# A change to a kernel

A Trainium2 kernel in Tile for eight cores. Each change is traced through the code before it is run; then its result is given, and at the end why.

## The inputs

From the reference program:

~~~python
kernel_name = 'mk_macaron_d1_jaxref_r4_55c593'
_drawn_inputs = setup_float32
def setup_float32(seed: int=0):
    np.random.seed(seed)
    _w = jnp.asarray
    def _L0_attn_setup():
        import jax, jax.numpy as jnp
        import numpy as np
        B, L, D = (4, 512, 512)
        E, N, DT, DC = (1024, 16, 128, 4)
        EPS = 1e-05
        key = jax.random.key(0)
        ks = jax.random.split(key, 12)
        s = lambda k, shape, scale: jax.random.normal(k, shape, jnp.float32) * scale
        return {'x': jax.random.normal(ks[0], (B, L, D), jnp.float32), 'norm_w': jnp.ones((D,), jnp.float32), 'W_skip': s(ks[1], (E, D), 0.02), 'W_in': s(ks[2], (E, D), 0.02), 'conv_w': s(ks[3], (E, 1, DC), 0.1), 'conv_b': jnp.zeros((E,), jnp.float32), 'Wd1': s(ks[4], (DT, E), 0.02), 'Wd2': s(ks[5], (E, DT), 0.02), 'bd2': jnp.zeros((E,), jnp.float32), 'WB': s(ks[6], (N, E), 0.02), 'WC': s(ks[7], (N, E), 0.02), 'A_log': s(ks[8], (E, N), 0.5), 'W_D': jnp.ones((E,), jnp.float32), 'W_out': s(ks[9], (D, E), 0.02)}
    _L0_attn_in = _L0_attn_setup()
    def _L0_ffn_setup():
        import jax, jax.numpy as jnp
        import numpy as np
        def _sparsify_2to4(h):
            B, S, I = h.shape
            g = h.reshape(B, S, I // 4, 4)
            a = jnp.abs(g)
            _, idx = jax.lax.top_k(a, 2)
            pos = jnp.arange(4)
            mask = (pos == idx[..., 0:1]) | (pos == idx[..., 1:2])
            return (g * mask.astype(g.dtype)).reshape(B, S, I)
        key = jax.random.key(0)
        k1, k2, k3, k4 = jax.random.split(key, 4)
        B, S, H, I = (4, 512, 512, 2048)
        x = jax.random.normal(k1, (B, S, H), dtype=jnp.float32)
        w_gate = jax.random.normal(k2, (H, I), dtype=jnp.float32) / np.sqrt(H)
        w_up = jax.random.normal(k3, (H, I), dtype=jnp.float32) / np.sqrt(H)
        w_down = jax.random.normal(k4, (I, H), dtype=jnp.float32) / np.sqrt(I)
        return {'x': x, 'w_gate': w_gate, 'w_up': w_up, 'w_down': w_down}
    _L0_ffn_in = _L0_ffn_setup()
    _d = {'L0_attn_x': _L0_attn_in['x'], 'L0_attn_norm_w': _L0_attn_in['norm_w'], 'L0_attn_W_skip': _L0_attn_in['W_skip'], 'L0_attn_W_in': _L0_attn_in['W_in'], 'L0_attn_conv_w': _L0_attn_in['conv_w'], 'L0_attn_conv_b': _L0_attn_in['conv_b'], 'L0_attn_Wd1': _L0_attn_in['Wd1'], 'L0_attn_Wd2': _L0_attn_in['Wd2'], 'L0_attn_bd2': _L0_attn_in['bd2'], 'L0_attn_WB': _L0_attn_in['WB'], 'L0_attn_WC': _L0_attn_in['WC'], 'L0_attn_A_log': _L0_attn_in['A_log'], 'L0_attn_W_D': _L0_attn_in['W_D'], 'L0_attn_W_out': _L0_attn_in['W_out'], 'L0_ffn_w_gate': _L0_ffn_in['w_gate'], 'L0_ffn_w_up': _L0_ffn_in['w_up'], 'L0_ffn_w_down': _L0_ffn_in['w_down']}
    _x0 = _d['L0_attn_x']
    _d['L0_attn_x'] = jax.random.normal(jax.random.fold_in(jax.random.key(0), 1), (8, 512, 512), dtype=_x0.dtype)
    del _x0
    return _d
def setup_float32(seed=0):
    import zlib
    import numpy as np
    out = dict(_drawn_inputs(seed))
    spreads = {'L0_attn_norm_w': (1.0, 0.2),
     'L0_attn_conv_b': (0.0, 0.1),
     'L0_attn_bd2': (0.0, 0.1),
     'L0_attn_W_D': (1.0, 0.2)}
    factors = {}
    for name, (base, spread) in spreads.items():
        noise = np.random.default_rng([zlib.crc32(name.encode()), seed]).standard_normal(out[name].shape)
        drawn = base * np.exp(spread * noise) if base else spread * noise
        out[name] = jnp.asarray(drawn.astype(out[name].dtype))
    for name, factor in factors.items():
        out[name] = (out[name] * factor).astype(out[name].dtype)
    return out
def setup_inputs():
    return {k: jnp.asarray(v).astype(jnp.bfloat16) for k, v in setup_float32(0).items()}
~~~

## The kernel

This version passes the check below. Parts that the changes do not touch are left out, as marked.

~~~python
import contextlib
import concourse.bass as bass
import concourse.tile as tile
from concourse import mybir
A = mybir.AluOpType
F = mybir.ActivationFunctionType
BF = mybir.dt.bfloat16
F32 = mybir.dt.float32
F16 = mybir.dt.float16
U16 = mybir.dt.uint16
ENG = mybir.EngineType
P = 128
L, D, I, E, N, DT = 512, 512, 2048, 1024, 16, 128
H = L // 2
ET = E // P
HS = 16.0
EPS = 1e-5
NG = 4
S = H + 2
RESET = 1e25
def input_shard_spec():
    return {"L0_attn_x": (("core_a", "core_b", "hbm"), None, None)}
def kernel(tc, ins, outs):
# ... lines 24 to 26 left out
    with (
# ... lines 28 to 32 left out
        tc.tile_pool(name="scr", bufs=1, space=bass.MemoryType.DRAM) as dp,
        tc.manual_schedule(engines={ENG.PE, ENG.Activation, ENG.DVE, ENG.Pool, ENG.SP}),
    ):
        ep0 = early.enter_context(tc.sbuf_pool(name="early0", bufs=1, side="right", reuse_waits="tile"))
        x_sb = ep0.tile([P, 4, D], BF, name="x_sb")
# ... lines 38 to 40 left out
        negA = cp.tile([P, ET, N], F32, name="negA")
        alog = cp.tile([P, ET, N], BF, name="alog")
        with nc.allow_non_contiguous_dma(reason="small parameter"):
            nc.scalar.dma_start(out=alog[:], in_=ins["L0_attn_A_log"].rearrange("(t p) n -> p t n", p=P))
        tiny = cp.tile([P, 4], F32, name="tiny")
# ... lines 46 to 48 left out
        ident = cp.tile([P, P], BF, name="ident")
# ... lines 50 to 54 left out
        mhalf = cp.tile([P, 1], F32, name="mhalf")
        nc.gpsimd.memset(mhalf[:], -0.5)
        ones16 = cp.tile([N, P], BF, name="ones16")
        nc.gpsimd.memset(ones16[:], 1.0)
        wg = [(wp if g < 3 else ep0).tile([P, 4, 512], BF, name=f"wg{g}") for g in range(4)]
        wu = [(wp if g < 3 else ep0).tile([P, 4, 512], BF, name=f"wu{g}") for g in range(4)]
        wd = ep0.tile([P, 4, 4, D], BF, name="wd")
# ... lines 62 to 67 left out
        def params(name, shape, src):
            raw = cp.tile([P, *shape], BF, name=name + "_r")
            with nc.allow_non_contiguous_dma(reason="small parameter"):
                nc.sync.dma_start(out=raw[:], in_=src)
            t = cp.tile([P, *shape], F32, name=name)
            praw[name] = (t, raw)
            return t
# ... lines 75 to 82 left out
        WskT = ep0.tile([P, 4, E], BF, name="WskT")
        xT2 = ep0.tile([P, 4, L], BF, name="xT2")
        ep = early.enter_context(tc.sbuf_pool(name="early", bufs=1, side="right", reuse_waits="tile"))
        WinT = ep.tile([P, 4, E], BF, name="WinT")
        dgc = ep.tile([P, ET, 4, P], BF, name="dgc")
        WoT = wp.tile([P, ET, D], BF, name="WoT")
        Wd1T = ep.tile([P, ET, DT], BF, name="Wd1T")
        Wd2T = ep.tile([P, E], BF, name="Wd2T")
        WBCT = ep.tile([P, ET + 3, 2 * N], BF, name="WBCT")
        dgD = wp.tile([P, ET, P], BF, name="dgD")
# ... lines 93 to 105 left out
        x1 = rp.tile([P, 4, D], F32, name="x1")
        PT = {}
        for i in range(2):
            PT[6 + i] = pp.tile([P, 512], F32, name=f"B{i}")
        def wides(pool, pre, n):
            for i in range(n):
                PT[f"w{i}"] = pool.tile([P, 4, H], F32, name=f"{pre}w{i}")
        def banks(pool, pre, ids):
            for i in ids:
                PT[i] = pool.tile([P, 512], F32, name=f"{pre}b{i}")
        def wide(i):
            return PT[f"w{i}"][:]
        def bank(i):
            return PT[i][:]
        def ln_stats(src, sp, m, eps, tiles=None):
            if tiles:
                mv, r, ve, st = tiles
            else:
                mv = sp.tile([P, 2], F32, name="mv", tag="mv", bufs=4)
                r = sp.tile([P, 1], F32, name="r", tag="r", bufs=4)
                ve = sp.tile([P, 1], F32, name="ve", tag="ve", bufs=4)
                st = sp.tile([P, 6], F32, name="st", tag="st", bufs=4)
# ... lines 128 to 132 left out
        def ln_apply(src, dst, m, mvr):
            mv, r = (t if isinstance(t, bass.AP) else t[:] for t in mvr)
            nc.vector.tensor_scalar(dst[:, m, :], src[:, m, :], mv[:, 0:1], r, A.subtract, A.mult)
        def pe_transpose(xln, b, m, strided):
            pt = bank(b).bitcast(BF)[:, 0 : 4 * P].rearrange("p (k c) -> p k c", k=4)
            for k in range(4):
                src = xln[:, m, k::4] if strided else xln[:, m, k * P : (k + 1) * P]
                nc.tensor.transpose(pt[:, k, :], src, ident[:])
            return pt
        def evac(pt, xT, m):
            nc.vector.tensor_copy(xT[:, :, m * P : (m + 1) * P], pt)
# ... lines 144 to 158 left out
        def gu_post(fp, pts, hs, g, c0, w, fast, direct=False):
            pg, pu = pts
            def tl(name, n, dt):
                return fp.tile([P, n, H], dt, name=name, tag=name, bufs=2)[:, :, 0:w]
# ... lines 163 to 187 left out
            (nc.vector if fast else nc.gpsimd).tensor_tensor(hs[g][:, :, c0 : c0 + w], h, mask, op=A.mult)
        def gu(fp, xT, hs, g, c0, w, fast=False):
            gu_post(fp, gu_mm(xT, g, c0, w), hs, g, c0, w, fast)
        def down_mm(wd, hs, m, b, gs):
            po = bank(b)
            for g in gs:
                for kk in range(4):
                    nc.tensor.matmul(
                        po, hs[g][:, kk, m * P : (m + 1) * P], wd[:, g, kk, :],
                        start=g == 0 and kk == 0, stop=g == 3 and kk == 3, skip_group_check=True,
                    )
            return po
        ALL = range(4)
        f1ps = contextlib.ExitStack()
        with tc.sbuf_pool(name="f1", bufs=1, reuse_waits="tile") as fp:
            p6 = f1ps.enter_context(tc.psum_pool(name="psf1", bufs=1, reuse_waits="tile"))
            wides(p6, "f", 3)
            warm = fp.tile([P, 512], BF, name="warm")
            nc.vector.memset(warm[:], 0.0)
            for i in range(10):
                nc.tensor.matmul(bank(6), warm[:, 0:P], warm[:], start=True, stop=True)
            xln = fp.tile([P, 4, D], BF, name="xln")
            xT = fp.tile([P, 4, L], BF, name="xT")
            hs = [fp.tile([P, 4, L], F16, name=f"hs{g}") for g in range(4)]
            def ln_half(hf):
                ms = (2 * hf, 2 * hf + 1)
                mvs = [ln_stats(x_sb, fp, m, EPS) for m in ms]
                for m, mvr in zip(ms, mvs):
                    ln_apply(x_sb, xln, m, mvr)
            def tr_half(hf):
                for m in (2 * hf, 2 * hf + 1):
                    evac(pe_transpose(xln, 6 + (m + 1) % 2, m, True), xT, m)
# ... lines 220 to 223 left out
            tr_half(1)
            nc.vector.tensor_scalar(negA[:], negA[:], -1.0, -1e-22, A.mult, A.min)
            def mk_dgc(t):
                nc.gpsimd.tensor_tensor(
                    dgc[:, t], ident[:].unsqueeze(1).to_broadcast([P, 4, P]),
                    praw["convw"][1][:, t, :].unsqueeze(2).to_broadcast([P, 4, P]), op=A.mult,
                )
            for g in ALL:
                pts = gu_mm(xT, g, 0, H) if g else pts0
                if g == 2:
                    for t, raw in praw.values():
                        nc.gpsimd.tensor_copy(t[:], raw[:])
                    nc.gpsimd.tensor_scalar(normw[:], normw[:], (1.0 + EPS) ** -0.5, None, A.mult)
                if g >= 2:
                    for t in range(2 * (g - 2), 2 * (g - 1)):
                        mk_dgc(t)
                gu_post(fp, pts, hs, g, 0, H, False)
            for g in ALL:
                pts = gu_mm(xT, g, H, H)
                if g < 3:
                    for t in range(4 + g, 5 + g if g < 2 else 8):
                        mk_dgc(t)
                for W in (WinT, WskT):
                    nc.vector.tensor_scalar(W[:, g, :], W[:, g, :], normw[:, g : g + 1], None, A.mult)
                gu_post(fp, pts, hs, g, H, H, g == 3)
            xln2 = fp.tile([P, 4, D], BF, name="xln2")
            E2 = EPS * EPS / (1.0 + EPS)
            def evac_x1(m, po):
                nc.vector.scalar_tensor_tensor(x1[:, m, :], po, 0.5 * HS, x_sb[:, m, :], A.mult, A.add)
            po = [None] * 4
            po[0] = down_mm(wd, hs, 0, 6, ALL)
            evac_x1(0, po[0])
# ... lines 256 to 263 left out
            def ubank(t):
                return bank(0 if t == 4 else 2 + t % 4)
            def proj(t, cs):
                for k in range(4):
                    nc.tensor.matmul(
                        ubank(t)[:, cs], WinT[:, k, t * P : (t + 1) * P], xT2[:, k, cs],
                        start=k == 0, stop=k == 3, skip_group_check=True,
                    )
            po[2] = down_mm(wd, hs, 2, 0, ALL)
            ln_apply(x1, xln2, 1, mv1)
            evac(pe_transpose(xln2, 6, 0, False), xT2, 0)
            evac_x1(2, po[2])
            mv2 = ln_stats(x1, fp, 2, E2)
            evac(pe_transpose(xln2, 7, 1, False), xT2, 1)
            ln_apply(x1, xln2, 2, mv2)
            down_mm(wd, hs, 3, 1, range(3))
            evac(pe_transpose(xln2, 6, 2, False), xT2, 2)
            po[3] = down_mm(wd, hs, 3, 1, [3])
            evac_x1(3, po[3])
            mv3 = ln_stats(x1, fp, 3, E2)
            ln_apply(x1, xln2, 3, mv3)
            for t in range(4):
                proj(t, slice(0, 3 * P))
            pt3 = pe_transpose(xln2, 7, 3, False)
            proj(4, slice(0, 3 * P))
            evac(pt3, xT2, 3)
            for t in range(4):
                proj(t, slice(3 * P, L))
            nc.gpsimd.tensor_tensor(
                dgD[:], ident[:].unsqueeze(1).to_broadcast([P, ET, P]),
                praw["wD"][1][:].unsqueeze(2).to_broadcast([P, ET, P]), op=A.mult,
            )
        with tc.sbuf_pool(name="mam", bufs=1, reuse_waits="tile") as mp:
            u = mp.tile([P, ET, L], BF, name="u")
            gt = mp.tile([P, ET, L], BF, name="gt")
            dgB = mp.tile([P, 2, N, P], BF, name="dgB")
            dgC = mp.tile([P, 2, 2, N, P], BF, name="dgC")
            dgE = mp.tile([P, 2, N - NG, P], BF, name="dgE")
            Bbc = mp.tile([P, NG, H], BF, name="Bbc")
            Cbc = mp.tile([P, NG, 2, H], BF, name="Cbc")
            cbb = mp.tile([P, H], BF, name="cbb")
            dl = mp.tile([P, ET, 3, S], BF, name="dl")
            du = mp.tile([P, ET, L], BF, name="du")
            bt = mp.tile([P, 6, 2 * N, 2], BF, name="bt")
            nc.gpsimd.memset(dl[:, :, 0, H:], 0.0)
            nc.gpsimd.memset(dl[:, :, 2, 1:2], RESET)
            dut, vt = {}, {}
            C2 = mp.tile([N, H], BF, name="C2")
            cbs = mp.tile([N, H], BF, name="cbs")
            def diags(dst, src, n):
                nc.vector.tensor_tensor(
                    dst.rearrange("p n (c w) -> p n c w", w=2),
                    ident[:].rearrange("p (c w) -> p c w", w=2).unsqueeze(1).to_broadcast([P, n, P // 2, 2]),
                    src.unsqueeze(2).to_broadcast([P, n, P // 2, 2]), op=A.mult,
                )
            def mk_dgB(n0, n):
                for lb in range(2):
                    diags(dgB[:, lb, n0 : n0 + n, :], bt[:, 2 + lb, n0 : n0 + n, :], n)
            def pool_dgC(a_, lb):
                for n0 in range(0, N, NG):
                    nc.gpsimd.tensor_tensor(
                        dgC[:, a_, lb, n0 : n0 + NG, :], ident[:].unsqueeze(1).to_broadcast([P, NG, P]),
                        bt[:, (2 if a_ else 4) + lb, N + n0 : N + n0 + NG, 0:1].to_broadcast([P, NG, P]), op=A.mult,
                    )
            def mk_dgE(lb):
                diags(dgE[:, lb], bt[:, lb, NG:N, :], N - NG)
            def mk_dgC(a_, lb):
                diags(dgC[:, a_, lb], bt[:, (2 if a_ else 4) + lb, N:, :], N)
            def s_tr(t):
                dut[t] = mp.tile([P, 2, P], BF, name="duT", tag="duT", bufs=5)
                nc.sync.dma_start_transpose(out=dut[t][:], in_=du[:, t, H:])
            def s_v(t):
                vt[t] = mp.tile([P, H], BF, name="v", tag="v", bufs=2)
                nc.gpsimd.tensor_tensor(vt[t][:], du[:, t, 0:H], cbb[:], op=A.mult)
            with tc.sbuf_pool(name="m1", bufs=1, reuse_waits="tile") as sp:
                p1 = bank(0)
                pBCw = bank(1)
                pBC = pBCw[0 : 2 * N, :]
                ups = {}
                def conv(t):
                    up = ups[t]
                    last = t == ET - 1
                    pet = (3, 1) if last else (1,) if t >= 5 else ()
                    pc = bank(6 + t % 2).rearrange("p (a k) -> p a k", a=2)
                    taps = [(0, 2, 1, 1), (0, 0, 1, 0), (1, 2, 0, 2), (1, 0, 0, 1)]
                    for c in pet:
                        nc.tensor.matmul(
                            pc, dgc[:, t, c, :], up[:, :, (c + 1) // 2 : (c + 1) // 2 + H],
                            start=c == pet[0], stop=False, skip_group_check=True,
                        )
                    for i, (oh, c, ih, off) in enumerate(taps):
                        nc.tensor.matmul(
                            pc[:, oh, :], dgc[:, t, c, :], up[:, ih, off : off + H],
                            start=i == 0 and not pet, stop=i == len(taps) - 1, skip_group_check=True,
                        )
                    src = pc
                    if not last:
                        src = sp.tile([P, 2, H], F32, name="cu", tag="cu", bufs=2)[:]
                        nc.vector.scalar_tensor_tensor(src, up[:, :, 2:], convw[:, t, 3:4], pc, A.mult, A.add)
                        if not pet:
                            nc.vector.scalar_tensor_tensor(src, up[:, :, 1 : 1 + H], convw[:, t, 1:2], src, A.mult, A.add)
                    nc.scalar.activation(
                        u[:, t, :].rearrange("p (a k) -> p a k", a=2), src, F.Silu, bias=convb[:, t : t + 1]
                    )
                def acc(t):
                    st, sp_ = t == 0, t == ET - 1
                    nc.tensor.matmul(p1, Wd1T[:, t, :], u[:, t, :], start=st, stop=sp_, skip_group_check=True)
                    nc.tensor.matmul(pBCw, WBCT[:, t : t + 4, :].rearrange("p t n -> p (t n)"), u[:, t, :], start=st, stop=sp_, skip_group_check=True)
                def evac_up(t):
                    up = ups[t] = sp.tile([P, 2, H + 2], BF, name="up", tag="up", bufs=5)
                    nc.gpsimd.memset(up[:, :, 0:2], 0.0)
                    nc.scalar.copy(up[:, :, 2:], ubank(t).rearrange("p (a k) -> p a k", a=2))
# ... lines 376 to 388 left out
                BC = sp.tile([2 * N, L], BF, name="BC")
                d1 = sp.tile([P, L], BF, name="d1")
# ... lines 391 to 393 left out
                scr = dp.tile([2 * N, L], BF, name="scr")
                nc.sync.dma_start(out=scr[:], in_=BC[:])
                nc.sync.dma_start(out=C2[:], in_=scr[N:, 0:H])
                def ld_B(dst, n0):
                    nc.sync.dma_start(out=dst, in_=scr[n0 : n0 + NG, 0:H].unsqueeze(0).to_broadcast([P, NG, H]))
                ld_B(Bbc[:], 0)
                def ld_C(dst, n0):
                    for a_, c0 in ((1, H), (0, 1)):
                        nc.sync.dma_start(
                            out=dst[:, :, a_, :],
                            in_=scr[N + n0 : N + n0 + NG, c0 : c0 + H].unsqueeze(0).to_broadcast([P, NG, H]),
                        )
                ld_C(Cbc, N - NG)
                def sbank(t):
                    return 2 + t % 4 if t < 6 else t
                def skip_mm(i):
                    t, k = i // 4, i % 4
                    nc.tensor.matmul(
                        bank(sbank(t)), WskT[:, k, t * P : (t + 1) * P], xT2[:, k, :],
                        start=k == 0, stop=k == 3, skip_group_check=True,
                    )
                    if k == 3 and t < 6:
                        nc.vector.tensor_copy(gt[:, t, :], bank(sbank(t)))
                def dview(t):
                    flat = dl[:, t].rearrange("p a s -> p (a s)")
                    return flat[:, 0 : 2 * (S + 1)].rearrange("p (a s) -> p a s", s=S + 1)[:, :, 0:H]
                def delta(t):
                    pd = bank(6 + t % 2)
                    nc.tensor.matmul(pd, Wd2T[:, t * P : (t + 1) * P], d1[:], start=True, stop=True, skip_group_check=True)
                    nc.scalar.activation(
                        dview(t), pd.rearrange("p (a k) -> p a k", a=2), F.Softplus, bias=bd2[:, t : t + 1]
                    )
                def dsum(t):
                    nc.gpsimd.tensor_tensor(dl[:, t, 2, 2 : H + 1], dl[:, t, 0, 1:H], dl[:, t, 1, 2 : H + 1], op=A.add)
                def dmul(t):
                    (nc.gpsimd if t else nc.vector).tensor_tensor(
                        du[:, t, :].rearrange("p (a k) -> p a k", a=2), dview(t),
                        u[:, t, :].rearrange("p (a k) -> p a k", a=2), op=A.mult,
                    )
                def skips(n):
                    pos[0] = min(4 * ET, pos[0] + n)
                    for i in range(pos[0] - n, pos[0]):
                        skip_mm(i)
                pos = [0]
                skips(3)
                for t in range(ET):
                    delta(t)
                    if t == 0:
                        ptb = bank(1).bitcast(BF)[:, 0 : 12 * N].rearrange("p (a n) -> p a n", a=6)
                        for lb in range(6):
                            c0 = lb * P if lb < 4 else 1 + (lb - 4) * P
                            nc.tensor.transpose(ptb[:, lb, :], BC[:, c0 : c0 + P], ident[0 : 2 * N, 0 : 2 * N])
                        nc.vector.tensor_copy(bt[:], ptb.unsqueeze(3).to_broadcast([P, 6, 2 * N, 2]))
                        dsum(0)
                        dmul(0)
                        s_tr(0)
                    skips(1)
                    if t == 1:
                        mk_dgB(0, 4)
                        mk_dgC(1, 0)
                    if t == 4:
                        nc.vector.tensor_tensor(cbs[:], BC[0:N, 0:H], C2[:], op=A.mult)
                    if 1 <= t < 5:
                        dmul(t)
                mk_dgE(0)
                skips(6)
                nc.tensor.matmul(bank(1)[:, 0:H], ones16[:], cbs[:], start=True, stop=True, skip_group_check=True)
                nc.vector.tensor_copy(cbb[:], bank(1)[:, 0:H])
                mk_dgB(4, 12)
# ... lines 463 to 466 left out
            with (
                tc.sbuf_pool(name="m3z", bufs=1, side="right", reuse_waits="tile") as zp,
                tc.sbuf_pool(name="m3", bufs=1, side="right", reuse_waits="tile") as sp,
            ):
                pyps = contextlib.ExitStack()
                pyp = pyps.enter_context(tc.psum_pool(name="pspy", bufs=1, reuse_waits="tile"))
                banks(pyp, "y", range(2))
                pbps = contextlib.ExitStack()
                wides(pbps.enter_context(tc.psum_pool(name="pspb", bufs=1, reuse_waits="tile")), "p", 2)
                GPT = N // NG
                G = ET * GPT
                at, bet, qt, pbt_, hwt, hTt, pyt, tht = ({} for _ in range(8))
                def s_exp(g):
                    t, n0 = g // GPT, (g % GPT) * NG
                    a = at[g] = sp.tile([P, 3, NG, H], F16, name="a", tag="a", bufs=5)
                    for j in range(NG):
                        rows = 2 if j >= NG - prod(g) else 3
                        nc.scalar.activation(
                            a[:, 0:rows, j, :], dl[:, t, 0:rows, 1 : H + 1], F.Exp, scale=negA[:, t, n0 + j : n0 + j + 1]
                        )
                def prod(g):
                    return (0, 0, NG, NG // 2)[g % GPT] if g >= GPT else 0
                def rpath(g):
                    return g >= GPT and g % GPT != 0
                def s_prod(g):
                    a = at[g]
                    j = NG - prod(g)
                    nc.gpsimd.memset(a[:, 2, j:, 0:1], 0.0)
                    nc.gpsimd.tensor_tensor(a[:, 2, j:, 1:H], a[:, 0, j:, 0 : H - 1], a[:, 1, j:, 1:H], op=A.mult)
                def s_be(g):
                    t, ng = g // GPT, g % GPT
                    b = bet[g] = sp.tile([P, NG, H], BF, name="be", tag="be", bufs=2)
                    nc.gpsimd.tensor_tensor(
                        b[:], (bb[ng] if g < GPT and ng else Bbc)[:],
                        du[:, t, 0:H].unsqueeze(1).to_broadcast([P, NG, H]), op=A.mult,
                    )
                def s_py(t):
                    py = pyt[t] = bank(t % 2)
                    nc.tensor.matmul(py, dgD[:, t, :], u[:, t, :], start=True, stop=False, skip_group_check=True)
                    nc.tensor.matmul(py[:, 0:H], ident[:], vt[t][:], start=False, stop=False, skip_group_check=True)
                def s_q(g):
                    t, n0 = g // GPT, (g % GPT) * NG
                    q = qt[g] = sp.tile([P, NG, H], BF, name="q", tag="q", bufs=2)
                    if rpath(g):
                        nc.vector.tensor_tensor(
                            q[:], at[g][:, 1], du[:, t, 0:H].unsqueeze(1).to_broadcast([P, NG, H]), op=A.mult
                        )
                        rT = qt[g] = sp.tile([P, NG, 2, P], BF, name="rT", tag="rT", bufs=4)
                        nc.sync.dma_start_transpose(
                            out=rT[:].rearrange("p n b e -> p (n b) e"), in_=q[:].rearrange("p n k -> p (n k)")
                        )
                    else:
                        nc.vector.tensor_tensor(q[:], at[g][:, 1], bet[g][:], op=A.mult)
                def s_pb(g):
                    t, n0 = g // GPT, (g % GPT) * NG
                    q = qt[g]
                    pb = pbt_[g] = wide(g % 2)
                    for j in range(0, NG, 2):
                        for lb in range(2):
                            nc.tensor.matmul(
                                pb[:, j : j + 2, lb * P : (lb + 1) * P], dut[t][:, lb, :],
                                dgB[:, lb, n0 + j : n0 + j + 2, :], start=lb == 0, stop=False, skip_group_check=True,
                            )
                    if rpath(g):
                        for j in range(NG):
                            for lb in range(2):
                                nc.tensor.matmul(
                                    pb[:, j, lb * P : (lb + 1) * P], q[:, j, lb, :], dgE[:, lb, n0 + j - NG, :],
                                    start=False, stop=True, skip_group_check=True,
                                )
                        return
                    for j in range(0, NG, 2):
                        nc.tensor.matmul(pb[:, j : j + 2, :], ident[:], q[:, j : j + 2, :], start=False, stop=True, skip_group_check=True)
                def s_scan(g):
                    t, n0 = g // GPT, (g % GPT) * NG
                    a = at[g]
                    hw = hwt[g] = zp.tile([P, 2, NG, H], BF, name="hw", tag="hw", bufs=4)
                    nc.vector.tensor_tensor_scan(
                        hw[:, 1].rearrange("p n k -> p (n k)"), a[:, 2].rearrange("p n k -> p (n k)"),
                        pbt_[g].rearrange("p n k -> p (n k)"), 0.0, A.mult, A.add,
                    )
                def w_pool(g):
                    return 1 <= g < G - 2 and (g < 6 or g % GPT != 3)
                def s_w(g, eng):
                    hTt[g] = zp.tile([P, 2, NG, 2, P], BF, name="hT", tag="hT", bufs=5)
                    eng.tensor_tensor(hwt[g][:, 0], at[g][:, 0], hwt[g][:, 1], op=A.mult)
                    if g >= GZ:
                        for a_ in (1, 0):
                            nc.vector.tensor_tensor(
                                hTt[g][:, a_].rearrange("p n b e -> p n (b e)"), hwt[g][:, a_], Cbc[:, :, a_, :], op=A.mult
                            )
                def s_hT(g, a_=None):
                    dst, src = hTt[g], hwt[g]
                    if a_ is None:
                        nc.sync.dma_start_transpose(
                            out=dst[:].rearrange("p a n b e -> p (a n b) e"), in_=src[:].rearrange("p a n k -> p (a n k)")
                        )
                    else:
                        nc.sync.dma_start_transpose(
                            out=dst[:, a_].rearrange("p n b e -> p (n b) e"), in_=src[:, a_].rearrange("p n k -> p (n k)")
                        )
                def s_acc(g):
                    fin = g % GPT == GPT - 1 and g != G - 1 or g == G - 2
                    t, n0 = g // GPT, (g % GPT) * NG
                    py, hT = pyt[t], hTt[g]
                    for a_ in (1, 0):
                        for j in range(NG):
                            last = fin and j == NG - 1 and a_ == 0
                            if g >= GZ:
                                z = hT[:, a_, j].rearrange("p b e -> p (b e)")
                                c0, w = (H, H) if a_ else (1, H - 1)
                                nc.tensor.matmul(
                                    py[:, c0 : c0 + w], ident[:], z[:, 0:w], start=False, stop=last, skip_group_check=True
                                )
                                continue
                            for lb in range(2):
                                c0 = H + lb * P if a_ else 1 + lb * P
                                w = P - 1 if not a_ and lb else P
                                nc.tensor.matmul(
                                    py[:, c0 : c0 + w], hT[:, a_, j, lb, :], dgC[:, a_, lb, n0 + j, 0:w],
                                    start=False, stop=last and lb == 1, skip_group_check=True,
                                )
                def s_tanh(t):
                    th = tht[t] = sp.tile([P, L], BF, name="th", tag="th", bufs=2)
                    nc.scalar.activation(th[:], gt[:, t, :], F.Tanh, scale=0.5)
                def s_out(t):
                    for hf in range(2) if t == ET - 1 else range(1):
                        cs = slice(hf * H, (hf + 1) * H) if t == ET - 1 else slice(0, L)
                        th = tht[t][:, cs]
                        nc.vector.scalar_tensor_tensor(th, th, 1.0, pyt[t][:, cs], A.add, A.mult)
                        nc.vector.tensor_tensor(gt[:, t, cs], th, gt[:, t, cs], op=A.mult)
                OB = (6, 7, 4, 5)
                def outproj(m, ts):
                    for t in ts:
                        nc.tensor.matmul(
                            bank(OB[m]), gt[:, t, m * P : (m + 1) * P], WoT[:, t, :],
                            start=t == 0, stop=t == ET - 1, skip_group_check=True,
                        )
                def x1_add(m):
                    nc.vector.scalar_tensor_tensor(x1[:, m, :], bank(OB[m]), 0.5, x1[:, m, :], A.mult, A.add)
                def ok(g):
                    return 0 <= g < G
                LAG = 4
                QS = 3
                GZ = G - 1
                accd = [0]
                def accs(upto):
                    while accd[0] <= upto:
                        g = accd[0]
                        s_acc(g)
                        if g % GPT == GPT - 1:
                            outs_due.append(g // GPT)
                        accd[0] += 1
                def keep_warm(n):
                    for _ in range(n):
                        nc.tensor.matmul(wide(0)[:, 0:2, :], ident[:], WoT[:, 0, :], start=True, stop=True, skip_group_check=True)
                def leads(i):
                    if i < 2:
                        return (i + 1,)
                    if i < 4:
                        return (2 * i - 1, 2 * i)
                    return (i + 3,)
                outs_due = []
                done = []
                for i in range(-3, G):
                    if ok(i + 4) and i > -3:
                        s_exp(i + 4)
                    if i == -3:
                        s_exp(0)
                        bb = {}
                        for ng in range(1, GPT):
                            bb[ng] = sp.tile([P, NG, H], BF, name="bb", tag="rT", bufs=4)
                            ld_B(bb[ng][:], ng * NG)
                        s_be(0)
                        s_be(1)
                        s_v(0)
                        dsum(1)
                        s_be(2)
                        dmul(5)
                        s_exp(1)
                    elif i == -2:
                        s_be(3)
                        dmul(6)
                        dmul(7)
                    elif i == -1:
                        s_q(0)
                        s_pb(0)
                        for t in range(1, 5):
                            s_tr(t)
                    elif ok(i + 4) and not rpath(i + 4):
                        s_be(i + 4)
                    if i >= QS and ok(i + 1):
                        s_pb(i + 1)
                    if ok(i):
                        s_scan(i)
                        if ok(i - 1) and 3 <= i < G - 2:
                            s_hT(i - 1)
                        for g in leads(i):
                            if ok(g):
                                s_q(g)
                        if ok(i - 1) and i < 3:
                            s_hT(i - 1)
                        if i < QS:
                            s_pb(i + 1)
                        if not w_pool(i):
                            s_w(i, nc.vector)
                        if w_pool(i):
                            s_w(i, nc.gpsimd)
                        for g in leads(i):
                            if ok(g) and prod(g):
                                s_prod(g)
                        if i == G - 2:
                            s_hT(i - 1)
                            s_hT(i)
                        if i % GPT == 1 and 2 + i // GPT < ET:
                            dsum(2 + i // GPT)
                        if i < 3:
                            mk_dgC(*((0, 0), (1, 1), (0, 1))[i])
                        if 2 <= i < 4:
                            nc.vector.tensor_copy(gt[:, 4 + i, :], bank(4 + i))
                        if i == 3:
                            mk_dgE(1)
                        if i % GPT == GPT - 2:
                            s_tanh(i // GPT)
                    if i >= 2 * GPT and i % GPT == 0 and i // GPT + 3 < ET:
                        s_tr(i // GPT + 3)
                    if ok(i + 2) and i + 2 > 0 and (i + 2) % GPT == 0:
                        s_v((i + 2) // GPT)
                    due, outs_due[:] = list(outs_due), []
                    for t in due:
                        s_out(t)
                    if i == G - 1:
                        keep_warm(4)
                    accs(i - LAG + (i >= G - 2))
                    if i >= 0 and i % GPT == 1:
                        s_py(i // GPT)
                    for t in done:
                        outproj(0, [t])
                        outproj(1, [t])
                    done = due
                accs(G - 3)
                for t in outs_due:
                    s_out(t)
                s_acc(G - 1)
# ... lines 711 to 722 left out
                x1_add(0)
                mv0 = ln_stats(x1, None, 0, EPS, (fst[:, 0:2], fst[:, 2:3], fst[:, 3:4], fst[:, 4:10]))
                x1_add(1)
                xln0 = sp.tile([P, 1, D], BF, name="th", tag="th", bufs=2)
                ln_apply(x1, xln0, 0, mv0)
                mv1 = ln_stats(x1, None, 1, EPS, (fst[:, 10:12], fst[:, 12:13], fst[:, 13:14], fst[:, 14:20]))
                outproj(3, range(5))
                pt0 = pe_transpose(xln0, 6, 0, True)
# ... lines 731 to 734 left out
        ):
            mine = gp.tile([P, 4, D], BF, name="mine")
            pieces = [(0, 0, D), (1, 0, D), (2, 0, D), (3, 0, D // 2), (3, D // 2, D)]
            every = [gp.tile([P, 8, c1 - c0], BF, name=f"every{j}") for j, (m, c0, c1) in enumerate(pieces)]
            for w_, wr, nm in ((wg, wgr, "wg3b"), (wu, wur, "wu3b")):
                w_[3] = fp.tile([P, 4, 512], BF, name=nm)
                nc.sync.dma_start(out=w_[3][:], in_=wr[:, :, 3 * 512 :])
            wd2 = fp.tile([P, 4, 4, D], BF, name="wd2")
            for g in range(4):
                nc.sync.dma_start(out=wd2[:, g, :, :], in_=wdr[g])
            xln = fp.tile([P, 4, D], BF, name="xlnb")
            xT = fp.tile([P, 4, L], BF, name="xTb")
            hs = [fp.tile([P, 4, L], F16, name=f"hsb{g}") for g in range(4)]
# ... lines 748 to 756 left out
            rot[0] = 0
            with tc.collective(replica_groups=[list(range(8))], shared_outs=[e[:] for e in every], sems=5) as cc:
                orr = out.rearrange("r (m p two) d -> two m p r d", two=2, p=P)
                def finish(m, po, first=0):
                    for j, (m_, c0, c1) in enumerate(pieces):
                        if m_ != m or c0 != first:
                            continue
                        nc.vector.scalar_tensor_tensor(
                            mine[:, m, c0:c1], po[:, c0:c1], 0.5 * HS, x1[:, m, c0:c1], A.mult, A.add
                        )
                        inc = cc.remote_dma_broadcast_einops(
                            every[j][:], mine[:, m, c0:c1], remote_sem=cc.sems[j], repeat="R p f -> S p R f"
                        )
                        cc.wait_inc(cc.sems[j], inc, acquire=[every[j][:]])
                        nc.sync.dma_start(out=orr[m // 2, m % 2][:, :, c0:c1], in_=every[j][:])
                def gate_up(g, w_, i, c0, w, o):
                    pt = wide(i)[:, :, o : o + w]
                    for kk in range(4):
                        for k in range(4):
                            nc.tensor.matmul(
                                pt[:, kk, :], w_[g][:, k, kk::4], xT[:, k, c0 : c0 + w],
                                start=k == 0, stop=k == 3, skip_group_check=True,
                            )
# ... lines 780 to 791 left out
                evac(pe_transpose(xln, 7, 3, True), xT, 3)
                gu_post(fp, pts0, hs, 0, 0, H, False)
                gate_up(1, wu, 0, 0, H, 0)
                pts1 = [wide(2), wide(0)]
# ... lines 796 to 810 left out
                def down3(c0, g):
                    for kk in range(4):
                        nc.tensor.matmul(
                            half[c0][:, c0 : c0 + D // 2], hs[g][:, kk, 3 * P :], wd2[:, g, kk, c0 : c0 + D // 2],
                            start=g == 0 and kk == 0, stop=g == 3 and kk == 3, skip_group_check=True,
                        )
# ... lines 817 to 824 left out
~~~

## The check

Each version is built for the chip and then run in the instruction-level simulator with its race detector on. The run must end, and the outputs must be finite and agree with the reference within bounds. A version can fail by a data race, a semaphore race, a deadlock, NaN or inf, wrong values, a read of memory that it has not written, or a refusal by the build. The simulator fills memory that was never written with NaN and refuses most reads of bytes that still belong to an earlier tile. Tile gives a tile its slot at its first write; tiles of one tag take their slots in the order in which the code first writes them, while other ready work may be reordered; a deadlock over slots is found when the kernel is built.

## Change 1, to the kernel above

~~~diff
--- before.py
+++ after.py
@@ -298,7 +298,7 @@
             gt = mp.tile([P, ET, L], BF, name="gt")
             dgB = mp.tile([P, 2, N, P], BF, name="dgB")
             dgC = mp.tile([P, 2, 2, N, P], BF, name="dgC")
-            dgE = mp.tile([P, 2, N - NG, P], BF, name="dgE")
+            dgE = mp.tile([P, 2, N, P], BF, name="dgE")
             Bbc = mp.tile([P, NG, H], BF, name="Bbc")
             Cbc = mp.tile([P, NG, 2, H], BF, name="Cbc")
             cbb = mp.tile([P, H], BF, name="cbb")
@@ -326,11 +326,11 @@
                         bt[:, (2 if a_ else 4) + lb, N + n0 : N + n0 + NG, 0:1].to_broadcast([P, NG, P]), op=A.mult,
                     )
             def mk_dgE(lb):
-                diags(dgE[:, lb], bt[:, lb, NG:N, :], N - NG)
+                diags(dgE[:, lb], bt[:, lb, 0:N, :], N)
             def mk_dgC(a_, lb):
                 diags(dgC[:, a_, lb], bt[:, (2 if a_ else 4) + lb, N:, :], N)
             def s_tr(t):
-                dut[t] = mp.tile([P, 2, P], BF, name="duT", tag="duT", bufs=5)
+                dut[t] = mp.tile([P, 2, P], BF, name="duT", tag="duT", bufs=8)
                 nc.sync.dma_start_transpose(out=dut[t][:], in_=du[:, t, H:])
             def s_v(t):
                 vt[t] = mp.tile([P, H], BF, name="v", tag="v", bufs=2)
@@ -487,7 +487,7 @@
                 def prod(g):
                     return (0, 0, NG, NG // 2)[g % GPT] if g >= GPT else 0
                 def rpath(g):
-                    return g >= GPT and g % GPT != 0
+                    return g >= GPT
                 def s_prod(g):
                     a = at[g]
                     j = NG - prod(g)
@@ -495,15 +495,22 @@
                     nc.gpsimd.tensor_tensor(a[:, 2, j:, 1:H], a[:, 0, j:, 0 : H - 1], a[:, 1, j:, 1:H], op=A.mult)
                 def s_be(g):
                     t, ng = g // GPT, g % GPT
-                    b = bet[g] = sp.tile([P, NG, H], BF, name="be", tag="be", bufs=2)
+                    b = bet[g] = zp.tile([P, 2, NG, H], BF, name="hT", tag="hT", bufs=5)[:, 0]
                     nc.gpsimd.tensor_tensor(
-                        b[:], (bb[ng] if g < GPT and ng else Bbc)[:],
+                        b, (bb[ng] if g < GPT and ng else Bbc)[:],
                         du[:, t, 0:H].unsqueeze(1).to_broadcast([P, NG, H]), op=A.mult,
                     )
                 def s_py(t):
                     py = pyt[t] = bank(t % 2)
                     nc.tensor.matmul(py, dgD[:, t, :], u[:, t, :], start=True, stop=False, skip_group_check=True)
                     nc.tensor.matmul(py[:, 0:H], ident[:], vt[t][:], start=False, stop=False, skip_group_check=True)
+                late = {}
+                def pe_tr(g):
+                    return False
+                def s_rT(eng, rT, q):
+                    eng.dma_start_transpose(
+                        out=rT[:].rearrange("p n b e -> p (n b) e"), in_=q[:].rearrange("p n k -> p (n k)")
+                    )
                 def s_q(g):
                     t, n0 = g // GPT, (g % GPT) * NG
                     q = qt[g] = sp.tile([P, NG, H], BF, name="q", tag="q", bufs=2)
@@ -512,11 +519,12 @@
                             q[:], at[g][:, 1], du[:, t, 0:H].unsqueeze(1).to_broadcast([P, NG, H]), op=A.mult
                         )
                         rT = qt[g] = sp.tile([P, NG, 2, P], BF, name="rT", tag="rT", bufs=4)
-                        nc.sync.dma_start_transpose(
-                            out=rT[:].rearrange("p n b e -> p (n b) e"), in_=q[:].rearrange("p n k -> p (n k)")
-                        )
+                        if pe_tr(g):
+                            late[g] = (rT, q)
+                        else:
+                            s_rT(nc.sync, rT, q)
                     else:
-                        nc.vector.tensor_tensor(q[:], at[g][:, 1], bet[g][:], op=A.mult)
+                        nc.vector.tensor_tensor(q[:], at[g][:, 1], bet[g], op=A.mult)
                 def s_pb(g):
                     t, n0 = g // GPT, (g % GPT) * NG
                     q = qt[g]
@@ -531,7 +539,7 @@
                         for j in range(NG):
                             for lb in range(2):
                                 nc.tensor.matmul(
-                                    pb[:, j, lb * P : (lb + 1) * P], q[:, j, lb, :], dgE[:, lb, n0 + j - NG, :],
+                                    pb[:, j, lb * P : (lb + 1) * P], q[:, j, lb, :], dgE[:, lb, n0 + j, :],
                                     start=False, stop=True, skip_group_check=True,
                                 )
                         return
@@ -546,10 +554,15 @@
                         pbt_[g].rearrange("p n k -> p (n k)"), 0.0, A.mult, A.add,
                     )
                 def w_pool(g):
-                    return 1 <= g < G - 2 and (g < 6 or g % GPT != 3)
+                    return 1 <= g < G - 2
                 def s_w(g, eng):
                     hTt[g] = zp.tile([P, 2, NG, 2, P], BF, name="hT", tag="hT", bufs=5)
-                    eng.tensor_tensor(hwt[g][:, 0], at[g][:, 0], hwt[g][:, 1], op=A.mult)
+                    if g >= 6 and w_pool(g) and g % GPT == 3:
+                        j = NG // 2
+                        nc.vector.tensor_tensor(hwt[g][:, 0, :j], at[g][:, 0, :j], hwt[g][:, 1, :j], op=A.mult)
+                        eng.tensor_tensor(hwt[g][:, 0, j:], at[g][:, 0, j:], hwt[g][:, 1, j:], op=A.mult)
+                    else:
+                        eng.tensor_tensor(hwt[g][:, 0], at[g][:, 0], hwt[g][:, 1], op=A.mult)
                     if g >= GZ:
                         for a_ in (1, 0):
                             nc.vector.tensor_tensor(
@@ -657,6 +670,8 @@
                         s_be(i + 4)
                     if i >= QS and ok(i + 1):
                         s_pb(i + 1)
+                    for g in list(late):
+                        s_rT(nc.tensor, *late.pop(g))
                     if ok(i):
                         s_scan(i)
                         if ok(i - 1) and 3 <= i < G - 2:
@@ -680,16 +695,16 @@
                             s_hT(i)
                         if i % GPT == 1 and 2 + i // GPT < ET:
                             dsum(2 + i // GPT)
-                        if i < 3:
-                            mk_dgC(*((0, 0), (1, 1), (0, 1))[i])
+                        if i in (0, 1, 3):
+                            mk_dgC(*((0, 0), (1, 1), None, (0, 1))[i])
                         if 2 <= i < 4:
                             nc.vector.tensor_copy(gt[:, 4 + i, :], bank(4 + i))
-                        if i == 3:
+                        if i == 2:
                             mk_dgE(1)
                         if i % GPT == GPT - 2:
                             s_tanh(i // GPT)
-                    if i >= 2 * GPT and i % GPT == 0 and i // GPT + 3 < ET:
-                        s_tr(i // GPT + 3)
+                    if 2 <= i < 5:
+                        s_tr(i + 3)
                     if ok(i + 2) and i + 2 > 0 and (i + 2) % GPT == 0:
                         s_v((i + 2) // GPT)
                     due, outs_due[:] = list(outs_due), []
~~~

### Trace

1. Hunks in order.
- `dgE` grows from [P,2,12,P] to [P,2,16,P] in `mam`.
- `mk_dgE` fills 16 states from `bt[:, lb, 0:N, :]`.
- Tag `duT`: 5 to 8 slots.
- `rpath` now also covers g = 4, 8, ..., 28.
- `s_be` takes half of an `hT` slot in `zp`; tag `be` goes.
- `late`, `pe_tr`, `s_rT` added; `s_q` uses them and reads `bet[g]`.
- `s_pb` indexes `dgE` with `n0 + j`.
- `w_pool` is true for g = 1..29; `s_w` splits g = 7, 11, ..., 27 between VectorE and GpSimd.
- A loop drains `late` on `nc.tensor`.
- `mk_dgC(0,1)` moves from i = 2 to 3, `mk_dgE(1)` from 3 to 2, `s_tr(5..7)` to i = 2, 3, 4.

2. Space, bytes per partition. `dgE` +4·2·128·2 = +2048. `duT` +3·512 = +1536. `be` frees 2·(4·256·2) = 4096, but in `m3`. So `mam` grows by 3584 during `m1` too, where nothing is freed; during `m3` the net is −512. Printed tiles alive in `m1`: `early0` 4096+8192+16384+8192+4096 = 40960; `early` 8192+8192+2048+2048+704 = 21184; `wp` 24576+8192+2048 = 34816; `x1` 8192; `mam` 8192+8192+8192+16384+8192 (dgE)+2048+4096+512+12384+8192+768+512+512+4096 (duT)+1024 = 83296; `m1` 4096+5160+2048 = 11304; constants about 1500. Sum about 201250 against about 212992 usable. Tiles in omitted lines cannot be added, and the printed ones leave over 11 KiB.

3. A DMA from `nc.tensor`? `pe_tr` ends in `return False`, so `late` stays empty and `s_rT(nc.tensor, ...)` is never traced. Every transpose is issued from `nc.sync`, one HWDGE stream. The Trainium skill (DMA: Bandwidth & Descriptors) names two transposing streams as the corrupting case, and no second one arises.

4. Values for g = 4, 8, .... Old path: pb[e,j,k] += a1·Bbc[j,k]·du[e,k], with `Bbc` from `scr[0:4, 0:H]`. New path: q = a1·du, transposed into `rT[k, j, lb, e]`, times `dgE[:, lb, n0+j, :]` = diag(bt[k, lb, n]). `bt` block lb = 0, 1 is the transpose of `BC[:, lb*P : lb*P+P]`, columns 0..255, rows 0..15 being B. The product is the same. Index `n0 + j` runs 0..3 for g = 4 and 12..15 for g = 31, inside 16. In `diags`, `src` is [P,16,2] with n = 16, matching `dst`.

5. Who writes `dgE` before the first read? `s_pb(i + 1)` under `i >= QS` reaches g = 4 at the top of i = 3 and reads both halves. `mk_dgE(0)` is in `m1`; `mk_dgE(1)` now sits in i = 2, before it.

6. `dgC[:, 0, 1]` is first read in `s_acc(0)`; `accs(i - LAG + ...)` gives upto = 0 at i = 4. The write at i = 3 is earlier. Blocks (0,0) at i = 0, (1,1) at i = 1 and (1,0) in `m1` are untouched, and the `None` at index 2 is never picked.

7. `duT`. Calls: `s_tr(0)` in `m1`, 1..4 at i = −1, 5..7 at i = 2..4: eight tiles, eight slots, none reused. Sources `du[:, 5..7]` come from `dmul(5)` at i = −3 and `dmul(6)`, `dmul(7)` at i = −2. First reads are `s_pb(20)`, `s_pb(24)`, `s_pb(28)`, far later.

8. Tag `hT`, 5 slots of 4096 bytes in both shapes (2·4·256·2 and 2·4·2·128·2). `s_be` now runs only for g = 0..3, since `not rpath(i + 4)` is false for i ≥ 0. Four be tiles take four slots; they are released by `s_q(0)` at i = −1, `s_q(1)` at 0, `s_q(2)` at 1, `s_q(3)` at 2. First writes of hT: hT0 at i = 1 (fifth slot), hT1 at i = 2 (be0's), hT2 at i = 3 (be1's), hT3 at i = 4, hT4 at i = 5. hT5 at i = 6 needs hT0, released by `s_acc(0)` at i = 4. Each release precedes the write that needs it. Only `[:, 0]` is written and only `bet[g]`, the same view, is read, so the unwritten half stays unread.

9. Tag `rT`, 4 slots, now one tile per group. bb1..bb3 hold three, released by `s_be(1..3)` at i ≤ −2. `leads`: i = 2 gives (3,4), i = 3 gives (5,6), then i+3. rT(g) is read by `s_pb(g)` at the top of trip g−1. Live tiles: i = 2: rT4; i = 3: `s_pb(4)`, then rT5, rT6; i = 4: `s_pb(5)`, then rT6, rT7; i = 5: rT7, rT8; i = 6: rT8, rT9. In steady state rT(i+2), rT(i+3) are live, plus rT(i+1) being read: three of four. Last: rT31 at i = 28, read at i = 30. In rotation rT8 follows rT4, long released.

10. Tag `q`, 2 slots. q3 at i = 2 is read by `s_pb(3)` in that trip, after both `s_q(3)` and `s_q(4)`. q4 needs q2's slot, released by `s_pb(2)` at i = 1. q5 needs q3 (released at i = 2), q6 needs q4 (released by its transpose at i = 2). On the sync queue rT4 precedes `s_hT(1)`, which waits on `s_w(1)` from i = 1. All waits point backwards, so no cycle forms.

11. Inputs of the earlier `s_q(4)`. `at[4]` comes from `s_exp(4)` at i = 0 with prod = 0, three rows, using `dsum(1)` from i = −3; `du[:, 1]` from `dmul(1)` in `m1`. The removed `s_be(4), s_be(8), ...` supplied only `bet[g]`, which the new branch does not read. `Bbc` keeps its reader `s_be(0)`.

12. PSUM flags for the new groups. `wide` is [P,4,256] fp32, two banks, one per j pair. `start=lb == 0` clears a bank, lb = 1 overwrites its clear columns, and the `dgE` matmuls with `start=False` add onto set bits, as the Trainium skill (PSUM — Partial Sum Buffer) states for accumulation. No further start lands in either bank before `s_scan`.

13. Split `s_w`. j = 2: VectorE writes `hwt[g][:, 0, :2]`, GpSimd `[:, 0, 2:]`; together all four states. Both read `at[g][:, 0]` and the scan result in SBUF, legal for GpSimd, from partition 0. For g = 7, `w_pool` is true, so one call with `eng = nc.gpsimd` is made. g = 3 takes the plain branch; g = 31 has `w_pool` false and stays whole on VectorE. `s_hT(g)` reads the full tile one trip later and depends on both writers; Tile generates those semaphores. The VectorE half follows `s_q` on its queue and depends on the scan of the same trip.

14. Weighing. No certain fault appeared. The remaining exposure is the 3584 extra bytes in `mam` during `m1`, where omitted tiles could eat into the 11 KiB margin. The riskiest new access is the read of `dgE[:, 1, 0:4]` by `s_pb(4)` at the top of i = 3, closed by `if i == 2: mk_dgE(1)`. The slot sharing in `hT` closes through the releases in step 8. The forecast is a pass, with a refusal for space as the next most likely result.

Verdict before the run: it passes the check (chance of passing: 82 in 100).

### Result

The version passed the check.

## Why change 1 passed

A near version read memory that it had not written, or went out of bounds:

~~~text
concourse.bass_interp.WorkerFailure: Worker process crashed during simulation: 1 (exit code 1), 2 (exit code 1), 3 (exit code 1), 4 (exit code 1), 5 (exit code 1), 6 (exit code 1), 7 (exit code 1), 8 (exit code 1)
Worker 1 raised RuntimeError: Attempt to read data for sbuf tensor dgE_953 (id: 158) accessed memory that's potentially conflicting with
- mn_705 (line 162, id: 124)
(The other workers' errors are in this exception's `raised`, and on stderr.)
~~~

From that version to this one:

~~~diff
--- before.py
+++ after.py
@@ -696,9 +696,9 @@
                         if i % GPT == 1 and 2 + i // GPT < ET:
                             dsum(2 + i // GPT)
-                        if i < 3:
-                            mk_dgC(*((0, 0), (1, 1), (0, 1))[i])
+                        if i in (0, 1, 3):
+                            mk_dgC(*((0, 0), (1, 1), None, (0, 1))[i])
                         if 2 <= i < 4:
                             nc.vector.tensor_copy(gt[:, 4 + i, :], bank(4 + i))
-                        if i == 3:
+                        if i == 2:
                             mk_dgE(1)
                         if i % GPT == GPT - 2:
~~~

The weakest place is the first read of `dgE[:, 1]`. With `rpath` reduced to `return g >= GPT`, group 4 takes the transposed path. `if i >= QS and ok(i + 1): s_pb(i + 1)` issues `s_pb(4)` at the top of trip i = 3, and its matmuls read `dgE[:, lb, n0 + j, :]` for lb = 0 and 1.

The rule comes from the code order and the check, which refuses most such reads, a matmul's operand as here among them: bytes of a tile that such a read takes must be written under its name earlier in the trace than that read. `mk_dgE(0)` runs in `m1`; `if i == 2: mk_dgE(1)` puts the second half one trip ahead.

The near version kept `if i == 3`, which stands below `s_pb(4)` in the same trip. Half 1 was read unwritten, and the message names `dgE_953` against `mn_705`, the earlier owner of those bytes: its line 162 is the `fp.tile` call of `tl` in `gu_post`, in pool `f1`, which closes before `mam` opens. The message does not name the instruction; in the printed code only `s_pb` reads `dgE`, and `s_pb(4)` is the one call that reads half 1 before `mk_dgE(1)` writes it. In the starting kernel `g % GPT != 0` kept group 4 off `dgE`, so the first reader was `s_pb(5)` at i = 4, after the write.

The `mk_dgC(0, 1)` move is safe either way: `s_acc(0)` first reads it at i = 4. A chip run is not run.

The trace in hindsight. The forecast was right. Step 5 decided it: `s_pb(4)` at the top of i = 3 against `mk_dgE(1)` at i = 2, the very line the near version lacks. Step 14 named it as the riskiest access.



Step 2's subtotals recompute (40960, 21184, 34816, 83296, 11304), but "constants about 1500" was a guess and the margin rested on left-out tiles; the result settles that the space fits. The slot chains of steps 8 to 10 are settled for the build and the simulator: no deadlock, no stale read. The closing calls after `s_acc(G - 1)` are left out and were not traced.

To carry over. When a predicate such as `rpath` is widened to more groups in a software-pipelined loop, find the trip and position of the new earliest reader of each tile on that path, and confirm every part it reads is written earlier in code order.
